# A change to a kernel

A Trainium2 kernel in raw Bass for eight cores. Each change is traced through the code before it is run; then its result is given, and at the end why.

## The inputs

From the reference program:

~~~python
kernel_name = 'mk_prb_d1_jaxref_1024_a08d0b'
def setup_inputs(seed: int = 0):
    np.random.seed(seed)
    _w = jnp.asarray
    def _L0_attn_setup():
        import jax, jax.numpy as jnp
        import numpy as np
        NUM_HEADS = 16
        PAD_ID = 0.0
        key = jax.random.key(seed)
        ks = jax.random.split(key, 9)
        B, T, C = (2, 2048, 1024)
        x = jax.random.normal(ks[0], (B, T, C), dtype=jnp.float32)
        lim = (6.0 / (C + C)) ** 0.5
        def w(k):
            return jax.random.uniform(k, (C, C), dtype=jnp.float32, minval=-lim, maxval=lim)
        def b(k):
            return jax.random.uniform(k, (C,), dtype=jnp.float32)
        return {'x': x, 'wq_w': w(ks[1]), 'wq_b': b(ks[2]), 'wk_w': w(ks[3]), 'wk_b': b(ks[4]), 'wv_w': w(ks[5]), 'wv_b': b(ks[6]), 'wo_w': w(ks[7]), 'wo_b': b(ks[8])}
    _L0_attn_in = _L0_attn_setup()
    def _L0_ffn_setup():
        import jax, jax.numpy as jnp
        import numpy as np
        B, S, D_MODEL, D_HIDDEN = (4, 2048, 1024, 4096)
        def act_quant(x):
            scale = 127.0 / jnp.clip(jnp.max(jnp.abs(x), axis=-1, keepdims=True), 1e-05)
            return jnp.clip(jnp.round(x * scale), -128, 127) / scale
        def weight_quant(w):
            scale = 1.0 / jnp.clip(jnp.mean(jnp.abs(w)), 1e-05)
            return jnp.clip(jnp.round(w * scale), -1, 1) / scale
        def bit_linear(x, w):
            xq = x + jax.lax.stop_gradient(act_quant(x) - x)
            wq = w + jax.lax.stop_gradient(weight_quant(w) - w)
            return jnp.einsum('bsd,hd->bsh', xq, wq)
        def depthwise_conv1d(x_bcl, w, b):
            y = jax.lax.conv_general_dilated(x_bcl, w, window_strides=(1,), padding=[(1, 1)], dimension_numbers=('NCH', 'OIH', 'NCH'), feature_group_count=x_bcl.shape[1])
            return y + b[None, :, None]
        key = jax.random.key(seed)
        ks = jax.random.split(key, 5)
        lim1 = 1.0 / np.sqrt(D_MODEL)
        lim2 = 1.0 / np.sqrt(D_HIDDEN)
        limc = 1.0 / np.sqrt(3.0)
        return {'x': jax.random.normal(ks[0], (B, S, D_MODEL), dtype=jnp.float32), 'w1': jax.random.uniform(ks[1], (D_HIDDEN, D_MODEL), jnp.float32, -lim1, lim1), 'conv_w': jax.random.uniform(ks[2], (D_HIDDEN, 1, 3), jnp.float32, -limc, limc), 'conv_b': jax.random.uniform(ks[3], (D_HIDDEN,), jnp.float32, -limc, limc), 'w2': jax.random.uniform(ks[4], (D_MODEL, D_HIDDEN), jnp.float32, -lim2, lim2)}
    _L0_ffn_in = _L0_ffn_setup()
    _d = {
        "L0_attn_x": _L0_attn_in["x"],
        "L0_attn_wq_w": _L0_attn_in["wq_w"],
        "L0_attn_wq_b": _L0_attn_in["wq_b"],
        "L0_attn_wk_w": _L0_attn_in["wk_w"],
        "L0_attn_wk_b": _L0_attn_in["wk_b"],
        "L0_attn_wv_w": _L0_attn_in["wv_w"],
        "L0_attn_wv_b": _L0_attn_in["wv_b"],
        "L0_attn_wo_w": _L0_attn_in["wo_w"],
        "L0_attn_wo_b": _L0_attn_in["wo_b"],
        "L0_ffn_w1": _L0_ffn_in["w1"],
        "L0_ffn_conv_w": _L0_ffn_in["conv_w"],
        "L0_ffn_conv_b": _L0_ffn_in["conv_b"],
        "L0_ffn_w2": _L0_ffn_in["w2"],
    }
    _x0 = _d["L0_attn_x"]
    _d["L0_attn_x"] = jax.random.normal(jax.random.fold_in(jax.random.key(seed), 1), (8, 2048, 1024), dtype=_x0.dtype)
    del _x0
    return _d
~~~

## The kernel

This version passes the check below. Parts that the changes do not touch are left out, as marked.

~~~python
import numpy as np
import ml_dtypes
from contextlib import ExitStack
import concourse.bass as bass
import concourse.mybir as mybir
from concourse.bass_utils import run_bass_kernel_spmd
from concourse.alu_op_type import AluOpType as OP
F32 = mybir.dt.float32
BF16 = mybir.dt.bfloat16
FP8 = mybir.dt.float8e4
I32 = mybir.dt.int32
RSEED = float(0x5F3759DF)
AF = mybir.ActivationFunctionType
AX = mybir.AxisListType.X
T, C, H, DH, DF = 2048, 1024, 16, 64, 4096
NT = T // 128
NCH = C // 128
NJC = DF // 128
NHP = H // 2
QB = 512
NQB = T // QB
TBS = 512
NTB = T // TBS
M32 = 12582912.0
M64 = 6755399441055744.0
EPS = 1e-5
# ... lines 27 to 29 left out
NP = 5
NB1 = 4
def _build():
    nc = bass.Bass("TRN2", target_bir_lowering=False)
    def din(name, shape, dt=F32):
        return nc.dram_tensor(name, list(shape), dt, kind="ExternalInput").ap()
# ... lines 36 to 45 left out
    out_d = nc.dram_tensor("out", [T, C], F32, kind="ExternalOutput").ap()
    w1q_d = nc.dram_tensor("w1q_stage", [NJC // 2, 128, 2048], FP8, kind="Internal").ap()
    w2q_d = nc.dram_tensor("w2q_stage", [NJC // 2, 128, 2048], FP8, kind="Internal").ap()
    res_d = nc.dram_tensor("res_stage", [T, C], F32, kind="Internal").ap()
    st = ExitStack()
    E = st.enter_context
    semn, cnt = {}, {}
    def sem(name):
        if name not in semn:
            semn[name] = E(nc.semaphore(name))
            cnt[name] = 0
        return semn[name]
    def inc(name, by=1):
        sem(name); cnt[name] += by
        return cnt[name]
    def val(name):
        sem(name); return cnt[name]
    identf = E(nc.sbuf_tensor("identf_s", [128, 128], F32))
    identb = E(nc.sbuf_tensor("identb_s", [128, 128], BF16))
    ones128 = E(nc.sbuf_tensor("ones128_s", [128, 128], F32))
    bqc = E(nc.sbuf_tensor("bqc", [128, 8], F32))
    bkc = E(nc.sbuf_tensor("bkc", [128, 8], F32))
    bvc = E(nc.sbuf_tensor("bvc", [128, 8], F32))
    cws = E(nc.sbuf_tensor("cws", [128, 96], F32))
    cwe = E(nc.sbuf_tensor("cwe_s", [128, 192], F32))
    cbc = E(nc.sbuf_tensor("cbc", [128, 32], F32))
    meff = E(nc.sbuf_tensor("meff", [128, 1], F32))
    meffneg = E(nc.sbuf_tensor("meffneg", [128, 1], F32))
    keep = E(nc.sbuf_tensor("keep", [128, 16], F32))
    negm = E(nc.sbuf_tensor("negm", [128, 16], F32))
    rstd = E(nc.sbuf_tensor("rstd", [128, 16], F32))
    nmr = E(nc.sbuf_tensor("nmr", [128, 16], F32))
    mvar = E(nc.sbuf_tensor("mvar", [128, 2 * 16], F32))
    mvv = mvar.ap().rearrange("p (t k) -> p t k", k=2)
    ln_w = E(nc.sbuf_tensor("ln_w", [128, 4 * 2], F32))
    shc = E(nc.sbuf_tensor("shc", [128, 16], F32))
    bst = E(nc.sbuf_tensor("bst", [128, 2 * 12], F32))
    wsum = E(nc.sbuf_tensor("wsum", [128, 2 * 32], F32))
    sw = E(nc.sbuf_tensor("sw", [128, 2], F32))
    mw = E(nc.sbuf_tensor("mw", [128, 2], F32))
    tiny = E(nc.sbuf_tensor("tiny", [128, 16], F32))
    mx4 = E(nc.sbuf_tensor("mx4", [128, 4], F32))
    rc4 = E(nc.sbuf_tensor("rc4", [128, 4], F32))
    rden = E(nc.sbuf_tensor("rden", [128, 8], F32))
    xqT = E(nc.sbuf_tensor("xqT", [128, NCH * 2048], BF16))
    xqTv = xqT.ap().rearrange("p (c t) -> p c t", c=NCH)
    att = ExitStack()
    A = att.enter_context
    xnT = A(nc.sbuf_tensor("xnT", [128, NCH * 2048], BF16))
    xnTv = xnT.ap().rearrange("p (c t) -> p c t", c=NCH)
    wv_sb = A(nc.sbuf_tensor("wv_sb", [128, 2 * 4096], BF16))
    wqk = A(nc.sbuf_tensor("wqk", [128, 4 * 1024], BF16))
    g_xh = nc.sbuf_tensor("xhead", [128, 8 * 1024], F32); xh = g_xh.__enter__()
    g_xh.__exit__(None, None, None)
    ctx = A(nc.sbuf_tensor("ctx", [128, NCH * 2048], BF16))
    ctxv = ctx.ap().rearrange("p (c t) -> p c t", c=NCH)
    strm = A(nc.sbuf_tensor("strm", [128, 4 * 1024], F32))
    g_z8 = nc.sbuf_tensor("z8", [128, 4 * 1024], FP8); z8 = g_z8.__enter__()
    g_z8.__exit__(None, None, None)
    qbuf = A(nc.sbuf_tensor("qbuf", [128, 2 * 1024], BF16))
    kT = A(nc.sbuf_tensor("kroll", [128, 2 * 2048], BF16))
    kTv = kT.ap().rearrange("p (s t) -> p s t", s=2)
    qz = A(nc.sbuf_tensor("qz", [128, 4 * 1024], BF16))
    v_sb = A(nc.sbuf_tensor("v_sb", [128, NT * H * 65], BF16))
    v_v = v_sb.ap().rearrange("p (t h d) -> p t h d", t=NT, h=H)
    probs = A(nc.sbuf_tensor("probs", [128, NP * 1024], BF16))
    cn = A(nc.sbuf_tensor("cn", [128, 2 * 512], BF16))
    cnv = cn.ap().rearrange("p (s q d) -> p s q d", s=2, q=4)
    psV = A(nc.psum_tensor("psV", [128, 1024], F32))
    psQ = A(nc.psum_tensor("psQ", [128, 1024], F32))
    psS = A(nc.psum_tensor("psS", [128, 2048], F32))
    blk = E(nc.Block())
    def on(engname, fn):
        getattr(blk, engname)(fn)
    def w_src(ch):
        if ch < W1CH:
            r, h = ch // 4, ch % 4
            return w1_d[r * 128:(r + 1) * 128, h * 1024:(h + 1) * 1024]
        return w2_d[(ch - W1CH) * 128:(ch - W1CH + 1) * 128, :]
    NW = W1CH + W2CH
    NIT = NHP * NQB
    NSTEP = NIT * NT
    HS = NT - 5
# ... lines 129 to 153 left out
    for kind, n in strm_items:
        for part in range(parts[kind]):
# ... lines 156 to 158 left out
            if kind == "x" and part == 3:
                ready_x[n] = i
            if kind == "m" and part == 0:
                ready_m = i
        acc += weight[kind]
# ... lines 164 to 170 left out
    for it in range(NIT):
# ... lines 172 to 176 left out
        if it < NIT - 2:
            big.insert(1 if it >= 4 else 0, ("q", it + 2, 0))
        for m, job in enumerate(big):
            due[job] = max(HS + 1, s0 + (0, 4, 8, 10)[m])
# ... lines 181 to 187 left out
    kinds = ["v", "v"]
    cur, nxt = None, 0
    credit = 0.0
    for step in range(HS, NSTEP):
        cap = cap_full if step < 25 * NT else cap_less
        credit = min(credit + cap[step % NT], 4.0)
        while credit > 0.3:
            if cur is None:
                ready = [jb for jb in wait_list if due[jb] <= step]
                if not ready or step < ends[-2] + evac_steps[kinds[-2]]:
                    break
                small = [jb for jb in ready if jb[0] in "txm"]
                cur, nxt = (small or ready)[0], 0
                wait_list.remove(cur)
            step_pieces[step].append((cur, nxt))
            credit -= piece_cost[cur[0]]
            nxt += 1
            if nxt == n_pieces[cur[0]]:
                ends.append(step)
                kinds.append(cur[0])
                cur = None
    assert cur is None and not wait_list, (cur, wait_list)
    first_z = min(i for i in range(NSTEP) for e in step_strm[i] if e[0] == "z")
    done_at = {jb: step for step in range(NSTEP) for jb, p in step_pieces[step]}
    assert done_at[("m", 0, 0)] < first_z and done_at[("x", NT - 1, 1)] < first_z
    assert all(done_at[("q", it, 0)] < it * NT - 2 for it in range(2, NIT))
    assert all(done_at[("k", hp, b)] < hp * 64 + 4 * b - 2 for hp in range(1, NHP) for b in range(4))
    assert all(done_at[("v", ti, q)] < q * 128 + ti - 1 for q in range(1, 4) for ti in range(NT))
    last_piece = {k: n - 1 for k, n in n_pieces.items()}
    step_jobs = {i: [j for j, p in step_pieces[i] if p == last_piece[j[0]]] for i in range(NSTEP)}
# ... lines 218 to 221 left out
    NJOB = len(jobs)
    J_QKV = max(n for n, j in enumerate(jobs) if j[0] in "kqv") + 1
    J_X = max(n for n, j in enumerate(jobs) if j[0] == "x") + 1
# ... lines 225 to 228 left out
    def slot(j):
        n = jidx[j] % 2
        return psQ[:, n * 512:(n + 1) * 512]
    loads = [e for e in strm_items if e[0] in "wxz"]
    lidx = {e: n for n, e in enumerate(loads)}
    def strm_slot(e):
        b = lidx[e] % 4
        return strm[:, b * 1024:(b + 1) * 1024]
    def a_sync(q):
# ... lines 238 to 243 left out
        def z_store(ch):
# ... lines 245 to 247 left out
            if ch < W1CH:
# ... lines 249 to 251 left out
                src = src.rearrange("p (j m) -> p j m", j=4)
            else:
                m = ch - W1CH
                dst = w2q_d[m // 2, :, (m % 2) * 1024:(m % 2 + 1) * 1024]
            q.dma_start(out=dst, in_=src).then_inc(sem(f"wqst{b}"), 16)
        for n, (kind, m) in enumerate(loads):
            b = n % 4
            if n >= 4:
                q.wait_ge(sem("sm_done"), n - 3)
            src = x_d[m * 128:(m + 1) * 128, :] if kind == "x" else w_src(m)
            q.dma_start(out=strm[:, b * 1024:(b + 1) * 1024],
                        in_=src).then_inc(sem(f"sm_l{b}"), 16)
            if n >= 4 and loads[n - 4][0] == "z":
                z_store(loads[n - 4][1])
        for ch in range(NW - 4, NW):
            z_store(ch)
    on("sync", a_sync)
    WQST = 16 * (NW // 4)
    def a_gload(g):
# ... lines 271 to 274 left out
        def dep(instr):
            instr.then_inc(sem("gv"), 1)
            gv[0] += 1
            g.wait_ge(sem("gv"), gv[0])
        def rsqrt(p):
            cols = slice(2 * p, 2 * p + 2)
            ve, y, a, b = (ln_w[:, 2 * k:2 * k + 2] for k in range(4))
            g.wait_ge(sem("ln_v"), 2 * (p + 1))
            dep(g.tensor_scalar(ve, mvv[:, cols, 1], EPS, None, OP.add))
            dep(g.tensor_scalar(y.bitcast(I32), ve.bitcast(I32), -0.5, RSEED, OP.mult, OP.add))
            for r in range(3):
# ... lines 286 to 290 left out
            dep(g.tensor_tensor(rstd[:, cols], y, a, OP.mult))
            dep(g.tensor_scalar(negm[:, cols], mvv[:, cols, 0], -1.0, None, OP.mult))
            g.tensor_tensor(nmr[:, cols], negm[:, cols], rstd[:, cols],
                            OP.mult).then_inc(sem("ln_s"), 1)
# ... lines 295 to 319 left out
    def a_scalar_consts(s):
        s.dma_start(out=identb[:], in_=idb_d[:]).then_inc(sem("cstb"), 16)
        for dst, src in [(bqc[:], bq_d[:]), (bkc[:], bk_d[:])]:
            s.dma_start(out=dst, in_=src).then_inc(sem("cstq"), 16)
    on("scalar", a_scalar_consts)
    CST = 16 * 6
    def a_scalar(s):
        def norm(i):
            if i % 2 == 0:
                s.wait_ge(sem("ln_s"), i // 2 + 1)
            if i >= 2:
                s.wait_ge(sem("ln_t"), 2 * (i - 1))
            b = i % 2
            s.activation(out=qbuf[:, b * 1024:(b + 1) * 1024],
                         in_=xh[:, (i % 8) * 1024:(i % 8 + 1) * 1024],
                         func=AF.Identity, bias=nmr[:, i:i + 1],
                         scale=rstd[:, i:i + 1]).then_inc(sem("ln_x"), 1)
        def tile_evac(i):
            for half in range(2):
                n = 2 * i + half
                s.wait_ge(sem("ln_t"), n + 1)
                s.activation(out=xnTv[:, 4 * half:4 * half + 4, i * 128:(i + 1) * 128],
                             in_=psS[:, 1024 + half * 512:1536 + half * 512].rearrange(
                                 "p (c t) -> p c t", c=4),
                             func=AF.Identity).then_inc(sem("ln_e"), 1)
        def exps(i):
            s.wait_ge(sem("p_s"), i + 1)
            if i >= NP:
                s.wait_ge(sem("p_pv"), i - NP + 1)
            b = 0 if i < HS else i % 2
            s.activation(out=probs[:, (i % NP) * 1024:(i % NP + 1) * 1024],
                         in_=psS[:, b * 1024:(b + 1) * 1024],
                         func=AF.Exp, scale=0.125, bias=-B0).then_inc(sem("p_e"), 1)
# ... lines 353 to 362 left out
    def a_tensor(t):
# ... lines 364 to 377 left out
        def piece(job, p):
            kind, a, b = job
            if p == 0 and jidx[job] >= 2:
                t.wait_ge(sem("pq_ev"), jidx[job] - 1)
            ps = slot(job)
# ... lines 383 to 412 left out
            elif kind == "x":
                t.wait_ge(sem("xq_w"), a + 1)
                for j in range(4):
                    o = (a % 2) * 1024 + (4 * b + j) * 128
                    mm = t.matmul(ps[:, j * 128:(j + 1) * 128], qbuf[:, o:o + 128], identb[:],
                                  start=True, stop=True)
            else:
                t.wait_ge(sem("ws_r"), 1)
                mm = t.matmul(ps[:, 0:2], ones128[:], tiny[:, 2:4], start=True, stop=True)
            if p == last_piece[kind]:
                mm.then_inc(sem("pq_pe"), 1)
        def scores(g):
# ... lines 425 to 430 left out
            elif g > HS:
                t.wait_ge(sem("p_e"), g - 1)
            b = 0 if g < HS else g % 2
            if kc == 0:
                t.wait_ge(sem("pq_ev"), jidx[("q", it, 0)] + 1)
            if it % NQB == 0 and kc % 4 == 0:
                t.wait_ge(sem("pq_ev"), jidx[("k", hp, kc // 4)] + 1)
            for hh in range(2):
# ... lines 439 to 443 left out
        def pv(g):
# ... lines 445 to 449 left out
            for hh in range(2):
                if kc == 0 and it >= 1:
                    t.wait_ge(sem("cn_w"), 2 * (it - 1) + hh + 1)
                for qt in range(4):
                    o = (g % NP) * 1024 + hh * 512 + qt * 128
                    mm = t.matmul(psV[:, hh * 512 + qt * 65:hh * 512 + (qt + 1) * 65],
                                  probs[:, o:o + 128], v_v[:, kc, 2 * hp + hh, :],
                                  start=(kc == 0 and qt == 0), stop=(kc == NT - 1),
                                  skip_group_check=True)
            mm.then_inc(sem("p_pv"), 1)
# ... lines 460 to 479 left out
    def a_vector(v):
# ... lines 481 to 484 left out
        v.wait_ge(sem("p0v"), 2)
        v.tensor_scalar(tiny[:, 1:2], tiny[:, 0:1], 2.0 ** 30, None,
                        OP.mult).then_inc(sem("p0v"), 1)
        v.wait_ge(sem("p0v"), 3)
        v.tensor_scalar(meff[:], tiny[:, 1:2], M64, M32,
                        OP.mult, OP.add).then_inc(sem("p0v"), 1)
        v.wait_ge(sem("p0v"), 4)
        v.tensor_scalar(meffneg[:], meff[:], -1.0, None, OP.mult).then_inc(sem("p0v"), 1)
        v.wait_ge(sem("p0v"), 5)
        dv = [0]
        def dep(instr):
            instr.then_inc(sem("dv"), 1)
            dv[0] += 1
        def stats(i):
            b = i % 8
            c = lambda j, k: bst[:, (i % 2) * 12 + j:(i % 2) * 12 + k]
            xt = xh[:, b * 1024:(b + 1) * 1024]
            v.wait_ge(sem(f"x_l{b}"), 16 * (i // 8 + 1))
            v.bn_stats(c(0, 6), xt[:, 0:512])
            dep(v.bn_stats(c(6, 12), xt[:, 512:1024]))
            v.wait_ge(sem("dv"), dv[0])
            dep(v.bn_aggr(mvar[:, 2 * i:2 * i + 2], c(0, 12)))
            v.wait_ge(sem("dv"), dv[0])
            v.tensor_scalar(keep[:, i:i + 1], xt[:, 0:1], mvar[:, 2 * i:2 * i + 1], 0.0,
                            OP.subtract, OP.not_equal).then_inc(sem("ln_v"), 1)
        def evac(job):
            kind, a, b = job
            ps = slot(job)
            v.wait_ge(sem("pq_pe"), jidx[job] + 1)
            if kind == "k":
                if a >= 2:
                    v.wait_ge(sem("p_s"), 64 * (a - 1))
                v.tensor_scalar(kTv[:, a % 2, b * 512:(b + 1) * 512], ps, bkc[:, a:a + 1], None,
                                OP.add).then_inc(sem("pq_ev"), 1)
            elif kind == "q":
                hp, o = a // NQB, (a % 4) * 1024
                if a == 0:
                    v.wait_ge(sem("qz0"), 1)
                if a >= 4:
                    v.wait_ge(sem("p_s"), NT * (a - 3))
                v.tensor_scalar(qz[0:64, o:o + 512], ps[0:64, :], bqc[0:64, hp:hp + 1], None,
                                OP.add)
                v.tensor_scalar(qz[64:128, o + 512:o + 1024], ps[64:128, :],
                                bqc[64:128, hp:hp + 1], None, OP.add).then_inc(sem("pq_ev"), 1)
            elif kind == "v":
                v.tensor_scalar(v_v[:, a, 4 * b:4 * b + 4, 0:64],
                                ps[:, 0:256].rearrange("p (h d) -> p h d", h=4),
                                keep[:, a:a + 1], None, OP.mult)
                v.tensor_copy(v_v[:, a, 4 * b:4 * b + 4, 64:65],
                              keep[:, a:a + 1].unsqueeze(1).to_broadcast([128, 4, 1])
                              ).then_inc(sem("pq_ev"), 1)
            elif kind == "t":
                hp, qb = a // NQB, a % NQB
                v.tensor_scalar(ctxv[:, hp, qb * 512:(qb + 1) * 512], ps, bvc[:, hp:hp + 1], None,
                                OP.add).then_inc(sem("pq_ev"), 1)
            elif kind == "x":
                v.tensor_copy(xqTv[:, 4 * b:4 * b + 4, a * 128:(a + 1) * 128],
                              ps.rearrange("p (c t) -> p c t", c=4)).then_inc(sem("pq_ev"), 1)
            else:
                v.tensor_scalar(mw[:], ps[:, 0:2], 1.0 / (C * DF), 1e-5,
                                OP.mult, OP.max).then_inc(sem("pq_ev"), 1)
                v.wait_ge(sem("pq_ev"), jidx[job] + 1)
                v.reciprocal(sw[:], mw[:])
                v.tensor_scalar(cws[:], cws[:], mw[:, 0:1], None, OP.mult)
                v.tensor_scalar(cwe[:], cwe[:], mw[:, 0:1], None,
                                OP.mult).then_inc(sem("wmv"), 1)
        def norm(it):
# ... lines 552 to 565 left out
        def strm_wait(e):
            n = lidx[e]
            v.wait_ge(sem(f"sm_l{n % 4}"), 16 * (n // 4 + 1))
        def strm_task(kind, n, part):
# ... lines 570 to 573 left out
            elif kind == "x":
# ... lines 575 to 582 left out
                elif part == 2:
                    v.wait_ge(sem("dv"), dv[0])
                    dep(v.tensor_scalar(tiny[:, 6:7], tiny[:, 5:6], 1e-5, None, OP.max))
                    v.wait_ge(sem("dv"), dv[0])
                    v.tensor_scalar(tiny[:, 7:8], tiny[:, 6:7], 1.0 / 127.0, None, OP.mult)
                    dep(v.reciprocal(tiny[:, 8:9], tiny[:, 6:7]))
                    v.wait_ge(sem("dv"), dv[0])
                    dep(v.tensor_scalar(tiny[:, 9:10], tiny[:, 8:9], 127.0, None, OP.mult))
                else:
                    v.wait_ge(sem("dv"), dv[0])
                    v.tensor_scalar(xt, xt, tiny[:, 9:10], meff[:, 0:1],
                                    OP.mult, OP.add).then_inc(sem("xq_a"), 1)
                    v.wait_ge(sem("xq_a"), 2 * n + 2)
                    if n < 2:
                        v.wait_ge(sem("ln_t"), 2 * NT)
                    else:
                        v.wait_ge(sem("pq_pe"), jidx[("x", n - 2, 1)] + 1)
                    xqv = v.tensor_scalar(qbuf[:, (n % 2) * 1024:(n % 2 + 1) * 1024], xt,
# ... lines 601 to 603 left out
            elif kind == "m":
                v.wait_ge(sem("sm_done"), lidx[("w", NW - 1)] + 1)
                v.reduce_sum(tiny[:, 2:3], wsum[:, 0:W1CH], axis=AX)
                v.reduce_sum(tiny[:, 3:4], wsum[:, W1CH:NW], axis=AX).then_inc(sem("ws_r"), 1)
            else:
                wt = strm_slot((kind, n))
                if part == 0:
                    strm_wait((kind, n))
                    v.wait_ge(sem("wmv"), 1)
                    sc = sw[:, 0:1] if n < W1CH else sw[:, 1:2]
                    v.tensor_scalar(wt, wt, sc, 1.0, OP.mult, OP.min).then_inc(sem("wz"), 1)
                elif part == 1:
                    v.wait_ge(sem("wz"), 2 * n + 1)
                    v.tensor_scalar(wt, wt, -1.0, meff[:, 0:1],
                                    OP.max, OP.add).then_inc(sem("wz"), 1)
                else:
                    v.wait_ge(sem("wz"), 2 * n + 2)
                    if n < 4:
                        v.wait_ge(sem("pq_pe"), J_X)
                    else:
                        v.wait_ge(sem(f"wqst{n % 4}"), 16 * (n // 4))
                    v.tensor_scalar(z8[:, (n % 4) * 1024:(n % 4 + 1) * 1024], wt,
                                    meffneg[:, 0:1], None, OP.add, saturate=False).then_inc(
                                        sem("wqv"), 1)
                    v.engine_nop().then_inc(sem("sm_done"), 1)
        for i in range(NT + 4):
            if i < NT:
                stats(i)
            if i == 4:
                v.wait_ge(sem("cstq"), 16 * 2)
            if 3 <= i:
                for job in head_after[i - 3]:
                    evac(job)
        v.wait_ge(sem("cst"), CST)
        for i in range(HS, NSTEP):
            it, s = divmod(i, NT)
            if s == 1 and it >= 1:
                norm(it - 1)
            for kind, n, part in step_strm[i]:
                strm_task(kind, n, part)
            for job in step_jobs[i]:
                evac(job)
        norm(NIT - 1)
        evac(("t", NIT - 1, 0))
    on("vector", a_vector)
    att.close()
    psA = E(nc.psum_tensor("psA", [128, 2048], F32))
    psC = E(nc.psum_tensor("psC", [128, 1536], F32))
    psX = E(nc.psum_tensor("psX", [128, 512], F32))
    NHR = 52
    NHQ = 4
    NB2 = 6
    LAG = 6
    NPAIR = (NTB - 1) * NJC
    NM2 = NPAIR + NJC
    g_wo = nc.sbuf_tensor("wo_bf", [128, 8 * 1024], BF16); wo_bf = g_wo.__enter__()
    g_wo.__exit__(None, None, None)
    hq = E(nc.sbuf_tensor("hq", [128, NHQ * 512], BF16))
    w2q_sb = E(nc.sbuf_tensor("w2q_sb", [128, NB2 * 2048], FP8))
    xarea = E(nc.sbuf_tensor("xarea", [128, 4 * 1024], F32))
    xb = xarea[:, 0:3 * 1024]
    bob = xarea[:, 3 * 1024:4 * 1024]
    xo = xarea
    w1q_sb = E(nc.sbuf_tensor("w1q_sb", [128, NB1 * 2048], FP8))
    ab = E(nc.sbuf_tensor("ab", [128, 4 * 512], F32))
    u_sb = E(nc.sbuf_tensor("u_sb", [128, 3 * 512], F32))
    shb_sb = E(nc.sbuf_tensor("shb_sb", [128, 512], F32))
    h_act = E(nc.sbuf_tensor("h_act", [128, NHR * 512], F32))
    amw = E(nc.sbuf_tensor("amw", [128, 2 * 512], F32))
    dg = amw[:, 512:1024]
    edge = E(nc.sbuf_tensor("edge", [128, NJC * 6], F32))
    def mbank(g):
        return psC[:, (g % 3) * 512:(g % 3) * 512 + 512]
    def gbank(k, j):
        if k == 2 * NTB - 1:
            return psX[:, 0:512] if j == 3 else psC[:, j * 512:(j + 1) * 512]
        return psA[:, j * 512:(j + 1) * 512]
    def h_slot(g):
        return (g + 16) % NHR
    def h_unit(r):
        if r >= NPAIR:
            o = h_slot(r) * 512
            return h_act[:, o:o + 512]
        tb, half, p = r // 32, (r % 32) // 16, r % 16
        o = h_slot(tb * NJC + 2 * p) * 512
        return h_act[:, o:o + 1024].rearrange("p (j t) -> p j t", j=2)[
            :, :, half * 256:(half + 1) * 256]
    def shb_unit(r):
        if r >= NPAIR:
            return shb_sb[:]
        half = (r % 32) // 16
        return shb_sb[:, half * 256:(half + 1) * 256].unsqueeze(1).to_broadcast([128, 2, 256])
    def hq_unit(r):
        o = (r % NHQ) * 512
        if r >= NPAIR:
            return hq[:, o:o + 512]
        return hq[:, o:o + 512].rearrange("p (j t) -> p j t", j=2)
    def w2_load_of(r):
        return r if r < NPAIR else NPAIR + (r - NPAIR) // 2
    def w2_step_after(n):
        return n + 1 if n < NPAIR else NPAIR + 2 * (n - NPAIR) + 2
    NW2 = NPAIR + NJC // 2
    def p5_gload(g):
        g.wait_ge(sem("pq_pe"), J_QKV)
        for cc in range(NCH):
            g.dma_start(out=wo_bf[:, cc * 1024:(cc + 1) * 1024],
                        in_=wo_d[cc * 128:(cc + 1) * 128, :]).then_inc(sem("pj_wo"), 16)
            inc("pj_wo", 16)
    on("gpsimd", p5_gload)
    PJWO = val("pj_wo")
    def p5_gpsimd(g):
        g.wait_ge(sem("pj_bob"), 16)
        for ti in range(NT):
# ... lines 717 to 721 left out
        for r in range(NM2):
            g.wait_ge(sem("f_chs"), min(r // NJC, NTB - 1) + 1)
            if r >= 2:
                g.wait_ge(sem("f_q"), r - 1)
            g.tensor_tensor(h_unit(r), h_unit(r), shb_unit(r), OP.mult).then_inc(sem("f_qa"), 1)
    on("gpsimd", p5_gpsimd)
    def p5_scalar(s):
# ... lines 729 to 731 left out
        def center_tap(tb, jc):
# ... lines 733 to 737 left out
            if g >= 3:
                s.wait_ge(sem("f_si"), g - 2)
            lo, hi = (1 if tb >= 1 else 0), (511 if 1 <= tb < NTB - 1 else 512)
            if tb >= 1:
                e = jc * 6 + 2 * tb - 2
# ... lines 743 to 750 left out
        def silu_one(tb, jc):
            g = tb * NJC + jc
            s.wait_ge(sem("f_cv"), g + 1)
            if g >= NHR:
                tp, jp = divmod(g - NHR, NJC)
                s.wait_ge(sem("f_q"), 32 * tp + 16 + jp // 2 + 1)
            o = h_slot(g) * 512
            s.activation(out=h_act[:, o:o + 512], in_=u_sb[:, (g % 3) * 512:(g % 3 + 1) * 512],
                         func=AF.Silu, bias=cbc[:, jc:jc + 1]).then_inc(sem("f_si"), 1)
        def abs_one(tb, jc):
            g = tb * NJC + jc
            s.wait_ge(sem("f_si"), g + 1)
            if g >= 4:
                s.wait_ge(sem("f_am"), g // 2 - 1)
            o = h_slot(g) * 512
            s.activation(out=ab[:, (g % 4) * 512:(g % 4 + 1) * 512], in_=h_act[:, o:o + 512],
                         func=AF.Abs).then_inc(sem("f_ab"), 1)
        def scale_rows(tb):
            s.wait_ge(sem("f_chb"), tb + 1)
            if tb >= 1:
                s.wait_ge(sem("f_qa"), tb * NJC)
            s.activation(out=shb_sb[:], in_=psX[:, 0:512],
                         func=AF.Identity).then_inc(sem("f_chs"), 1)
        NG = NTB * NJC
        for g in range(NG + 3):
            tb, jc = divmod(g, NJC)
            if 1 <= tb < NTB and jc == 5:
                scale_rows(tb - 1)
            if g < NG:
# ... lines 780 to 786 left out
    def p5_tensor(t):
        def proj(ti):
            for co in range(2):
                n = ti * 2 + co
                if n >= 4:
                    t.wait_ge(sem("pj_ev"), n - 3)
                for cc in range(NCH):
                    mm = t.matmul(psA[:, (n % 4) * 512:(n % 4) * 512 + 512],
                                  ctxv[:, cc, ti * 128:(ti + 1) * 128],
                                  wo_bf[:, cc * 1024 + co * 512:cc * 1024 + (co + 1) * 512],
                                  start=(cc == 0), stop=(cc == NCH - 1))
                mm.then_inc(sem("pj_o"), 1)
        def mm1(tb, jc):
            g = tb * NJC + jc
            n, b = g // 2, (g // 2) % NB1
            t.wait_ge(sem(f"f_w1l{b}"), 16 * (n // NB1 + 1))
            o = b * 2048 + (g % 2) * 128
            if g >= 3:
                t.wait_ge(sem("f_cv"), g - 2)
            for cc in range(NCH):
                mm = t.matmul(mbank(g),
                              w1q_sb[:, o + cc * 256:o + cc * 256 + 128],
                              xqTv[:, cc, tb * 512:tb * 512 + 512],
                              start=(cc == 0), stop=(cc == NCH - 1))
            if tb == 0:
                if jc >= 1:
                    t.wait_ge(sem("f_e"), jc)
                for cc in range(NCH):
                    halo = xqT[:, cc * 2048 + 511:cc * 2048 + 511 + 1536].rearrange(
                        "p (b w) -> p b w", b=3)[:, :, 0:2]
                    mm = t.matmul(psX[:, jc * 6:jc * 6 + 6],
                                  w1q_sb[:, o + cc * 256:o + cc * 256 + 128],
                                  halo, start=(cc == 0), stop=(cc == NCH - 1))
            mm.then_inc(sem("f_m1"), 1)
        def mm2_one(k, r, j, jc, col):
            o = (r % NHQ) * 512 + col
            w = (w2_load_of(r) % NB2) * 2048 + (jc % 2) * 1024 + (j % 2) * 512
            return t.matmul(gbank(k, j), hq[:, o:o + 128], w2q_sb[:, w:w + 512],
                            start=(jc == 0), stop=(jc == NJC - 1))
        def w2_wait(r):
            n = w2_load_of(r)
            t.wait_ge(sem(f"f_w2l{n % NB2}"), 16 * (n // NB2 + 1))
        def mm2_pair(r):
            k, p = r // 16, r % 16
            t.wait_ge(sem("f_q"), r + 1)
            w2_wait(r)
            if p in (0, 15):
                for j in range(4):
                    if p == 0 and k >= 1:
                        t.wait_ge(sem("f_fin"), 4 * (k - 1) + j + 1)
                    for m in range(2):
                        mm = mm2_one(k, r, j, 2 * p + m, m * 256 + (j // 2) * 128)
                    if p == 15 and j < 3:
                        mm.then_inc(sem("f_bk"), 1)
            else:
                for m in range(2):
                    for j in range(4):
                        mm = mm2_one(k, r, j, 2 * p + m, m * 256 + (j // 2) * 128)
            mm.then_inc(sem("f_m2"), 1)
        def chain_max(tb):
            t.wait_ge(sem("f_cha"), tb + 1)
            if tb >= 1:
                t.wait_ge(sem("f_chs"), tb)
            for j in range(4):
                mm = t.transpose(psX[:, j * 128:(j + 1) * 128],
                                 amw[:, j * 128:(j + 1) * 128], identf[:])
            mm.then_inc(sem("f_cht"), 1)
        def chain_rows(tb):
            t.wait_ge(sem("f_chd"), 4 * (tb + 1))
            for j in range(4):
                mm = t.matmul(psX[:, j * 128:(j + 1) * 128], ones128[:],
                              dg[:, j * 128:(j + 1) * 128], start=True, stop=True)
            mm.then_inc(sem("f_chb"), 1)
        t.wait_ge(sem("p_e"), NSTEP)
        mm1(0, 0)
        j_t = ("t", NIT - 1, 0)
        t.wait_ge(sem("pq_ev"), jidx[j_t] - 1)
        t.wait_ge(sem("cn_w"), 2 * NIT)
        for j in range(4):
            mm = t.matmul(slot(j_t)[:, j * 128:(j + 1) * 128], cnv[:, (NIT - 1) % 2, j, :],
                          identb[:], start=True, stop=True)
        mm.then_inc(sem("pq_pe"), 1)
        mm1(0, 1)
        t.wait_ge(sem("pq_ev"), NJOB)
        t.wait_ge(sem("pj_wo"), PJWO)
        for ti in range(NT):
            proj(ti)
            for jc in (2 * ti + 2, 2 * ti + 3):
                if jc < NJC:
                    mm1(0, jc)
        for tb in range(1, NTB):
            for jc in range(NJC):
                mm1(tb, jc)
                r = (tb - 1) * NJC + jc - LAG
                if r == 0:
                    t.wait_ge(sem("pj_ev"), 2 * NT)
                if r >= 0:
                    mm2_pair(r)
                if jc == 3:
                    chain_max(tb - 1)
                if jc == 4:
                    chain_rows(tb - 1)
        for r in range(NPAIR - LAG, NPAIR):
            mm2_pair(r)
            if r == NPAIR - 3:
                chain_max(NTB - 1)
            if r == NPAIR - 1:
                chain_rows(NTB - 1)
        t.wait_ge(sem("f_chs"), NTB)
        t.wait_ge(sem("f_cv"), NTB * NJC)
        k6, k7 = 2 * NTB - 2, 2 * NTB - 1
        for jc in range(NJC - 4):
            r = NPAIR + jc
            t.wait_ge(sem("f_q"), r + 1)
            w2_wait(r)
            for j in range(4):
                if jc == 0:
                    t.wait_ge(sem("f_fin"), 4 * (k6 - 1) + j + 1)
                mm2_one(k6, r, j, jc, (j // 2) * 128)
            for j in range(4):
                mm = mm2_one(k7, r, j, jc, 256 + (j // 2) * 128)
            mm.then_inc(sem("f_m2"), 1)
        for jc in range(NJC - 4, NJC):
            t.wait_ge(sem("f_q"), NPAIR + jc + 1)
            w2_wait(NPAIR + jc)
        for k, col in ((k6, 0), (k7, 256)):
            for j in range(4):
                for jc in range(NJC - 4, NJC):
                    mm = mm2_one(k, NPAIR + jc, j, jc, col + (j // 2) * 128)
                mm.then_inc(sem("f_bk"), 1)
    on("tensor", p5_tensor)
    def p5_vector(v):
        v.wait_ge(sem("wmv"), 1)
        def evac(ti):
            b = ti % 3
            for co in range(2):
                n = ti * 2 + co
                v.wait_ge(sem("pj_o"), n + 1)
                v.wait_ge(sem("pj_xb"), ti + 1)
                dst = xb[:, b * 1024 + co * 512:b * 1024 + (co + 1) * 512]
                v.tensor_tensor(dst, psA[:, (n % 4) * 512:(n % 4) * 512 + 512], dst,
                                OP.add).then_inc(sem("pj_ev"), 1)
        def conv(tb, jc):
            g = tb * NJC + jc
            ub = g % 3
            ps = mbank(g)
            ua = u_sb[:, ub * 512:(ub + 1) * 512]
            if tb == 0:
                v.wait_ge(sem("f_m1"), g + 1)
                v.tensor_tensor(edge[:, jc * 6:jc * 6 + 6], psX[:, jc * 6:jc * 6 + 6],
                                cwe[:, jc * 6:jc * 6 + 6], OP.mult).then_inc(sem("f_e"), 1)
            v.wait_ge(sem("f_c1"), g + 1)
            v.scalar_tensor_tensor(ua[:, 1:512], ps[:, 0:511], cws[:, jc * 3:jc * 3 + 1],
                                   ua[:, 1:512], OP.mult, OP.add).then_inc(sem("f_o2"), 1)
            v.wait_ge(sem("f_o2"), g + 1)
            tap3 = v.scalar_tensor_tensor(ua[:, 0:511], ps[:, 1:512],
                                          cws[:, jc * 3 + 2:jc * 3 + 3],
                                          ua[:, 0:511], OP.mult, OP.add)
            if tb >= 1:
                tap3.then_inc(sem("f_cv"), 1)
            else:
                tap3.then_inc(sem("f_o3"), 1)
                v.wait_ge(sem("f_o3"), g + 1)
                v.wait_ge(sem("f_e"), jc + 1)
                v.tensor_tensor(ua[:, 511:512], ua[:, 511:512],
                                edge[:, jc * 6 + 1:jc * 6 + 2], OP.add).then_inc(sem("f_cv"), 1)
        def amax(tb, p):
            n = tb * 16 + p
            v.wait_ge(sem("f_ab"), 2 * n + 2)
            pair = ab[:, (n % 2) * 1024:(n % 2 + 1) * 1024]
            if p == 0:
                if tb >= 1:
                    v.wait_ge(sem("f_chb"), tb)
                v.tensor_copy(amw[:], pair).then_inc(sem("f_am"), 1)
            else:
                v.wait_ge(sem("f_am"), n)
                v.tensor_tensor(amw[:], amw[:], pair, OP.max).then_inc(sem("f_am"), 1)
        def amax_fold(tb):
            v.wait_ge(sem("f_am"), 16 * tb + 16)
            v.tensor_tensor(amw[:, 0:512], amw[:, 0:512], amw[:, 512:1024],
                            OP.max).then_inc(sem("f_cha"), 1)
        def chain(tb):
            v.wait_ge(sem("f_cht"), tb + 1)
            v.reduce_max(mx4[:], psX[:, 0:512].rearrange("p (j t) -> p j t", j=4),
                         axis=AX).then_inc(sem("f_v"), 1)
            v.wait_ge(sem("f_v"), 4 * tb + 1)
            v.tensor_scalar(mx4[:], mx4[:], 1e-5, None, OP.max).then_inc(sem("f_v"), 1)
            v.wait_ge(sem("f_v"), 4 * tb + 2)
            v.reciprocal(rc4[:], mx4[:]).then_inc(sem("f_v"), 1)
            v.tensor_scalar(shc[:, tb * 4:tb * 4 + 4], mx4[:], 1.0 / 127.0, mw[:, 1:2],
                            OP.mult, OP.mult).then_inc(sem("f_v"), 1)
            v.wait_ge(sem("f_v"), 4 * tb + 4)
            for j in range(4):
                v.tensor_scalar(dg[:, j * 128:(j + 1) * 128], identf[:], rc4[:, j:j + 1],
                                127.0, OP.mult, OP.mult).then_inc(sem("f_chd"), 1)
        def rnd(r):
            v.wait_ge(sem("f_qa"), r + 1)
            if r >= NHQ:
                v.wait_ge(sem("f_m2"), r - NHQ + 1)
            v.tensor_scalar(hq_unit(r), h_unit(r), meff[:, 0:1], meffneg[:, 0:1],
                            OP.add, OP.add).then_inc(sem("f_q"), 1)
        def finals(k):
            tb, half = k // 2, k % 2
            for j in range(4):
                if k >= 2 * NTB - 2:
                    v.wait_ge(sem("f_bk"), 3 * (2 * NTB - 2) + 4 * (k % 2) + j + 1)
                elif j < 3:
                    v.wait_ge(sem("f_bk"), 3 * k + j + 1)
                else:
                    v.wait_ge(sem("f_m2"), 16 * (k + 1))
                b = (k % 2) * 2 + j // 2
                if j % 2 == 0:
                    v.wait_ge(sem(f"f_xl{b}"), 16 * (k // 2 + 1))
                ti = tb * 4 + half * 2 + j // 2
                osl = xo[:, b * 1024 + (j % 2) * 512:b * 1024 + (j % 2) * 512 + 512]
                v.scalar_tensor_tensor(osl, gbank(k, j), shc[:, ti:ti + 1], osl,
                                       OP.mult, OP.add).then_inc(sem("f_fin"), 1)
        for ti in range(NT):
            for jc in (2 * ti, 2 * ti + 1):
                conv(0, jc)
                if jc >= 5 and jc % 2 == 1:
                    amax(0, (jc - 5) // 2)
            evac(ti)
        for tb in range(1, NTB):
            for jc in range(NJC):
                if jc == 21:
                    finals(2 * tb - 2)
                if jc == 5 and tb >= 2:
                    finals(2 * tb - 3)
                r = (tb - 1) * NJC + jc - LAG + 1
                if r >= 0:
                    rnd(r)
                conv(tb, jc)
                if jc == 0:
                    amax(tb - 1, 14)
                if jc == 2:
                    amax(tb - 1, 15)
                    amax_fold(tb - 1)
                if jc == 3:
                    chain(tb - 1)
                if jc >= 5 and jc % 2 == 1:
                    amax(tb, (jc - 5) // 2)
        for r in range(NPAIR - LAG + 1, NPAIR):
            rnd(r)
            if r == NPAIR - LAG + 1:
                amax(NTB - 1, 14)
            if r == NPAIR - LAG + 2:
                amax(NTB - 1, 15)
                amax_fold(NTB - 1)
            if r == NPAIR - 3:
                chain(NTB - 1)
        finals(2 * NTB - 3)
        for jc in range(NJC):
            rnd(NPAIR + jc)
        finals(2 * NTB - 2)
        finals(2 * NTB - 1)
    on("vector", p5_vector)
    def p5_sync(q):
        def x_load(ti):
            b = ti % 3
            if ti >= 3:
                q.wait_ge(sem(f"pj_st{b}"), 16 * (ti // 3))
            q.dma_start(out=xb[:, b * 1024:(b + 1) * 1024],
                        in_=x_d[ti * 128:(ti + 1) * 128, :]).then_inc(sem(f"pj_xl{b}"), 16)
        def res_store(ti):
            b = ti % 3
            q.wait_ge(sem("pj_ev"), 2 * ti + 2)
            q.dma_start(out=res_d[ti * 128:(ti + 1) * 128, :],
                        in_=xb[:, b * 1024:(b + 1) * 1024]).then_inc(sem(f"pj_st{b}"), 16)
            inc(f"pj_st{b}", 16)
        def w1_load(n):
            b = n % NB1
            if n >= NB1:
                q.wait_ge(sem("f_m1"), 2 * (n - NB1) + 2)
            q.dma_start(out=w1q_sb[:, b * 2048:(b + 1) * 2048],
                        in_=w1q_d[n % (NJC // 2)]).then_inc(sem(f"f_w1l{b}"), 16)
        def w2_load(n):
            if n >= NB2:
                q.wait_ge(sem("f_m2"), w2_step_after(n - NB2))
            q.dma_start(out=w2q_sb[:, (n % NB2) * 2048:(n % NB2 + 1) * 2048],
                        in_=w2q_d[n % 16]).then_inc(sem(f"f_w2l{n % NB2}"), 16)
        def xr_load(k):
            for m in range(2):
                b = (k % 2) * 2 + m
                if k >= 2:
                    q.wait_ge(sem(f"f_st{b}"), 16 * (k // 2))
                ti = 2 * k + m
                q.dma_start(out=xo[:, b * 1024:(b + 1) * 1024],
                            in_=res_d[ti * 128:(ti + 1) * 128, :]).then_inc(sem(f"f_xl{b}"), 16)
        def out_store(k):
            for m in range(2):
                b = (k % 2) * 2 + m
                ti = 2 * k + m
                q.wait_ge(sem("f_fin"), 4 * k + 2 * m + 2)
                q.dma_start(out=out_d[ti * 128:(ti + 1) * 128, :],
                            in_=xo[:, b * 1024:(b + 1) * 1024]).then_inc(sem(f"f_st{b}"), 16)
                inc(f"f_st{b}", 16)
        q.wait_ge(sem("pq_pe"), J_QKV)
        q.dma_start(out=bob, in_=bob_d[:]).then_inc(sem("pj_bob"), 16)
        for ti in range(3):
            x_load(ti)
        q.wait_ge(sem("wqv"), NW)
        for b in range(4):
            q.wait_ge(sem(f"wqst{b}"), WQST)
        for n in range(NB1):
            w1_load(n)
        for ti in range(NT):
            res_store(ti)
            w1_load(ti + NB1)
            if ti >= 1 and ti + 2 < NT:
                x_load(ti + 2)
        q.wait_ge(sem("pj_o"), 2 * NT)
        NW1 = NTB * NJC // 2
        for i in range(NJC, NTB * NJC):
            n = i // 2 + NB1
            if i % 2 == 1 and n < NW1:
                w1_load(n)
            if NJC <= i < NJC + NB2:
                w2_load(i - NJC)
            if i == NJC + 4:
                for b in range(3):
                    q.wait_ge(sem(f"pj_st{b}"), val(f"pj_st{b}"))
                xr_load(0)
                xr_load(1)
            r = i - NJC - LAG
            if r >= 0:
                w2_load(r + NB2)
                k = r // 16
                if k >= 1 and r % 16 == 3:
                    out_store(k - 1)
                if k >= 1 and r % 16 == 10 and k + 1 < 2 * NTB - 2:
                    xr_load(k + 1)
        for n in range(NPAIR - LAG + NB2, NW2):
            w2_load(n)
            if n == NPAIR + NB2 + 1:
                out_store(2 * NTB - 3)
                xr_load(2 * NTB - 2)
            if n == NPAIR + NB2 + 6:
                xr_load(2 * NTB - 1)
        out_store(2 * NTB - 2)
        out_store(2 * NTB - 1)
        for b in range(4):
            q.wait_ge(sem(f"f_st{b}"), val(f"f_st{b}"))
    on("sync", p5_sync)
    st.close()
    return nc
_NC_CACHE = [None]
def kernel(L0_attn_x, L0_attn_wq_w, L0_attn_wq_b, L0_attn_wk_w, L0_attn_wk_b,
           L0_attn_wv_w, L0_attn_wv_b, L0_attn_wo_w, L0_attn_wo_b,
           L0_ffn_w1, L0_ffn_conv_w, L0_ffn_conv_b, L0_ffn_w2):
    f32 = lambda a: np.ascontiguousarray(np.asarray(a, dtype=np.float32))
    x = f32(L0_attn_x)
    def colswizzle(w, nb, bw):
        wt = np.asarray(w, dtype=np.float32).T
        return np.ascontiguousarray(
            wt.reshape(8, 128, nb, bw).transpose(2, 1, 0, 3).reshape(nb, 128, 8 * bw))
    wq_t = colswizzle(L0_attn_wq_w, 8, 128)
    wk_t = colswizzle(L0_attn_wk_w, 8, 128)
    wv_t = colswizzle(L0_attn_wv_w, 4, 256)
    wo_t = f32(np.asarray(L0_attn_wo_w).T)
# ... lines 1147 to 1154 left out
    cwe = f32(np.tile(cw.reshape(128, 32, 3)[:, :, (0, 2)], (1, 1, 3)).reshape(128, 192))
    ones128 = np.ones((128, 128), dtype=np.float32)
    identf = np.eye(128, dtype=np.float32)
    identb = np.eye(128, dtype=ml_dtypes.bfloat16)
    if _NC_CACHE[0] is None:
        _NC_CACHE[0] = _build()
    nc = _NC_CACHE[0]
# ... lines 1162 to 1170 left out
~~~

## The check

Each version is built for the chip and then run in the instruction-level simulator with its race detector on. The run must end, and the outputs must be finite and agree with the reference within bounds. A version can fail by a data race, a semaphore race, a deadlock, NaN or inf, wrong values, a read of memory that it has not written, or a refusal by the build. The simulator fills memory that was never written with NaN and refuses most reads of bytes that still belong to an earlier tile.

## Change 1, to the kernel above

~~~diff
--- before.py
+++ after.py
@@ -654,8 +654,20 @@
     NHQ = 4
     NB2 = 6
     LAG = 6
+    LAG_END = 10
     NPAIR = (NTB - 1) * NJC
     NM2 = NPAIR + NJC
+    R_END = NPAIR - LAG_END
+    step_at, nr = {}, 0
+    for g in range(NJC + LAG, NTB * NJC):
+        if g // NJC < NTB - 1 or g % NJC not in (23, 25, 27, 29):
+            step_at[g] = nr
+            nr += 1
+    assert nr == R_END
+    step_at[NTB * NJC] = R_END
+    NPT = 12
+    m1_after = [range(2 + (5 * ti + 1) // 2, 2 + (5 * ti + 6) // 2) for ti in range(NPT)]
+    assert m1_after[NPT - 1].stop == NJC
     g_wo = nc.sbuf_tensor("wo_bf", [128, 8 * 1024], BF16); wo_bf = g_wo.__enter__()
     g_wo.__exit__(None, None, None)
     hq = E(nc.sbuf_tensor("hq", [128, NHQ * 512], BF16))
@@ -869,39 +881,51 @@
         mm1(0, 1)
         t.wait_ge(sem("pq_ev"), NJOB)
         t.wait_ge(sem("pj_wo"), PJWO)
-        for ti in range(NT):
+        for ti in range(NPT):
             proj(ti)
-            for jc in (2 * ti + 2, 2 * ti + 3):
-                if jc < NJC:
-                    mm1(0, jc)
+            for jc in m1_after[ti]:
+                mm1(0, jc)
         for tb in range(1, NTB):
             for jc in range(NJC):
+                if tb == 1 and NPT + jc < NT:
+                    proj(NPT + jc)
                 mm1(tb, jc)
-                r = (tb - 1) * NJC + jc - LAG
+                r = step_at.get(tb * NJC + jc)
                 if r == 0:
                     t.wait_ge(sem("pj_ev"), 2 * NT)
-                if r >= 0:
+                if r is not None:
                     mm2_pair(r)
                 if jc == 3:
                     chain_max(tb - 1)
                 if jc == 4:
                     chain_rows(tb - 1)
-        for r in range(NPAIR - LAG, NPAIR):
+        for r in range(R_END, NPAIR):
             mm2_pair(r)
-            if r == NPAIR - 3:
+            if r == R_END + 4:
                 chain_max(NTB - 1)
-            if r == NPAIR - 1:
+            if r == R_END + 6:
                 chain_rows(NTB - 1)
         t.wait_ge(sem("f_chs"), NTB)
         t.wait_ge(sem("f_cv"), NTB * NJC)
         k6, k7 = 2 * NTB - 2, 2 * NTB - 1
-        for jc in range(NJC - 4):
+        for jc in range(2):
             r = NPAIR + jc
             t.wait_ge(sem("f_q"), r + 1)
             w2_wait(r)
             for j in range(4):
+                mm2_one(k7, r, j, jc, 256 + (j // 2) * 128)
+        for jc in range(2):
+            r = NPAIR + jc
+            for j in range(4):
                 if jc == 0:
                     t.wait_ge(sem("f_fin"), 4 * (k6 - 1) + j + 1)
+                mm = mm2_one(k6, r, j, jc, (j // 2) * 128)
+            mm.then_inc(sem("f_m2"), 1)
+        for jc in range(2, NJC - 4):
+            r = NPAIR + jc
+            t.wait_ge(sem("f_q"), r + 1)
+            w2_wait(r)
+            for j in range(4):
                 mm2_one(k6, r, j, jc, (j // 2) * 128)
             for j in range(4):
                 mm = mm2_one(k7, r, j, jc, 256 + (j // 2) * 128)
@@ -1001,21 +1025,23 @@
                 osl = xo[:, b * 1024 + (j % 2) * 512:b * 1024 + (j % 2) * 512 + 512]
                 v.scalar_tensor_tensor(osl, gbank(k, j), shc[:, ti:ti + 1], osl,
                                        OP.mult, OP.add).then_inc(sem("f_fin"), 1)
-        for ti in range(NT):
-            for jc in (2 * ti, 2 * ti + 1):
+        for ti in range(NPT + 1):
+            for jc in (m1_after[ti - 1] if ti >= 1 else range(2)):
                 conv(0, jc)
                 if jc >= 5 and jc % 2 == 1:
                     amax(0, (jc - 5) // 2)
-            evac(ti)
+            if ti < NPT:
+                evac(ti)
         for tb in range(1, NTB):
             for jc in range(NJC):
-                if jc == 21:
-                    finals(2 * tb - 2)
-                if jc == 5 and tb >= 2:
-                    finals(2 * tb - 3)
-                r = (tb - 1) * NJC + jc - LAG + 1
-                if r >= 0:
+                r = step_at.get(tb * NJC + jc)
+                if r is not None and r % 16 == 15:
+                    finals(r // 16)
+                r = step_at.get(tb * NJC + jc + 1)
+                if r is not None:
                     rnd(r)
+                if tb == 1 and NPT + jc < NT:
+                    evac(NPT + jc)
                 conv(tb, jc)
                 if jc == 0:
                     amax(tb - 1, 14)
@@ -1026,17 +1052,19 @@
                     chain(tb - 1)
                 if jc >= 5 and jc % 2 == 1:
                     amax(tb, (jc - 5) // 2)
-        for r in range(NPAIR - LAG + 1, NPAIR):
+        for r in range(R_END + 1, NPAIR):
             rnd(r)
-            if r == NPAIR - LAG + 1:
+            if r == R_END + 1:
                 amax(NTB - 1, 14)
-            if r == NPAIR - LAG + 2:
+            if r == R_END + 4:
                 amax(NTB - 1, 15)
                 amax_fold(NTB - 1)
-            if r == NPAIR - 3:
+            if r == R_END + 6:
                 chain(NTB - 1)
+        rnd(NPAIR)
+        rnd(NPAIR + 1)
         finals(2 * NTB - 3)
-        for jc in range(NJC):
+        for jc in range(2, NJC):
             rnd(NPAIR + jc)
         finals(2 * NTB - 2)
         finals(2 * NTB - 1)
@@ -1090,9 +1118,13 @@
             q.wait_ge(sem(f"wqst{b}"), WQST)
         for n in range(NB1):
             w1_load(n)
+        n = NB1
         for ti in range(NT):
             res_store(ti)
-            w1_load(ti + NB1)
+            units = m1_after[ti].start if ti < NPT else NJC
+            while 2 * (n - NB1) + 2 <= units:
+                w1_load(n)
+                n += 1
             if ti >= 1 and ti + 2 < NT:
                 x_load(ti + 2)
         q.wait_ge(sem("pj_o"), 2 * NT)
@@ -1108,15 +1140,15 @@
                     q.wait_ge(sem(f"pj_st{b}"), val(f"pj_st{b}"))
                 xr_load(0)
                 xr_load(1)
-            r = i - NJC - LAG
-            if r >= 0:
+            r = step_at.get(i)
+            if r is not None:
                 w2_load(r + NB2)
                 k = r // 16
                 if k >= 1 and r % 16 == 3:
                     out_store(k - 1)
                 if k >= 1 and r % 16 == 10 and k + 1 < 2 * NTB - 2:
                     xr_load(k + 1)
-        for n in range(NPAIR - LAG + NB2, NW2):
+        for n in range(R_END + NB2, NW2):
             w2_load(n)
             if n == NPAIR + NB2 + 1:
                 out_store(2 * NTB - 3)
~~~

### Trace

1. Hunks in order.
 - Constants: `LAG_END`, `R_END`, `step_at`, `NPT`, `m1_after`; no storage.
 - Tensor: 12 projections are interleaved with block 0 and `proj(12..15)` move into block 1; `mm2_pair` follows `step_at`; `chain_max`/`chain_rows` of the last block move; the tail runs k7 before k6 for jc 0 and 1 (psC, psX, psA, `f_m2`).
 - Vector: `conv`/`evac` order, `finals` keyed on r, last `amax`/`chain` moved, `rnd(96)` and `rnd(97)` placed ahead of `finals(5)`.
 - Sync: `w1_load` is paced by a while loop; `w2_load`, `out_store` and `xr_load` follow `step_at`.

2. Tables. NTB=4, NJC=32, NPAIR=96, so R_END=86. The g range 38..127 has 90 entries; removing 119, 121, 123 and 125 leaves 86, so the assert holds. Values: 38→0, 118→80, 120→81, 122→82, 124→83, 126→84, 127→85, 128→86. Up to g=118 this equals the old `g-38`. `m1_after` starts are 2, 5, 7, 10, 12, ..., 30, and the stop of each is the next start; the last stop is 2+30=32. Units 2..31 each appear once.

3. Block 0 between tensor and vector. Tensor: mm1 0, 1, proj 0, mm1 2, 3, 4, proj 1, mm1 5, 6, proj 2. Vector: conv 0, 1, evac 0, conv 2, 3, 4, evac 1, conv 5, 6. Can they block each other? `mm1(0,jc)` waits `f_e` ≥ jc, from conv jc-1, and `f_cv` ≥ g-2. At mm1 5 that is conv 4, ahead of evac 1, and everything vector does before it needs only proj 0 and mm1 0..4. The engines list the work in one order, and `proj` waits `pj_ev` ≥ n-3, two tiles back. At the end, vector's ti=12 runs conv 30, 31; then evac 12 stands ahead of conv 32 just as proj 12 stands ahead of mm1 32. No cycle in this phase.

4. `w1_load` pacing. After `res_store(0)` units=2: n=4 needs 2, so it is loaded; n=5 needs 4 and stays. ti=1, units 5: n=5. ti=11, units 30: up to n=18. ti=12, units 32: n=19, then nothing. The later loop's first load is i=33, n=20: contiguous. Each needs `f_m1` ≤ units, reached before proj(ti). Tensor needs pair 17 at most before proj(15) is out (mm1 32..34 use pairs 16, 17), so the sync wait `pj_o` ≥ 32 cannot starve it. Slot reuse still waits `f_m1`.

5. Do projections in block 1 read reused memory? The order of allocation puts `hq` (4096 B) and `w2q_sb` (12288 B) exactly on `wo_bf` (16384 B), and `h_act` starts at byte 57344 of the freed area, where `ctx` (32768 B) starts.
 - `w2_load` comes after `pj_o` ≥ 32.
 - The first `hq` write, `rnd(0)`, needs `f_qa`, hence `f_chs`, hence `chain_rows(0)` after mm1(1,4), behind proj(15).
 - `h_slot(g)=(g+16)%52` gives slots 16..51 to g=0..35; `ctx` covers slots 0..15, first written by silu 36. That waits `f_cv` ≥ 37; conv 36 follows `evac(15)` on vector, which waited `pj_o` ≥ 32. The read of `ctx` is therefore complete with a margin of one unit.

6. PSUM and staging for the moved projections. psA is next written by `mm2_pair(0)` behind `t.wait_ge(sem("pj_ev"), 2 * NT)`. `xr_load(1)` overwrites `bob`; it stands behind all `pj_st` waits, behind `evac(15)`, which waited `pj_xb` ≥ 16. The gpsimd lines that raise `pj_xb` are left out; their loop is not changed.

7. `h_act` reuse under the slower steps. Silu(g) waits `f_q` ≥ 32tp+16+jp//2+1, and conv g needs silu g-3, because `center_tap` waits `f_si` ≥ g-2. Conv 119 needs silu 116, `f_q` 81: vector has done rnd 81, count 82. Conv 120: 81. Conv 122: silu 119 needs 82, have 83. Conv 124: silu 121 needs 83, have 84. Conv 126: 84, have 86. Silu 127 needs 86, rnd 85, done at g=126. The skipped steps do not starve scalar.

8. `rnd` against tensor. Vector at g issues `rnd(step_at[g+1])`, waiting `f_m2` ≥ r-3. At g=125, rnd 84 needs pair 80, issued at tensor g=118. At g=127, rnd 86 needs pair 82, at g=122. `finals(r//16)` fires for r=15, 31, 47, 63, 79; g=117 gives finals 4, the former jc=21. Positions are unchanged and finals 5 remains in the tail.

9. Last chain. Vector: rnd 87, amax 14, rnd 88..90, amax 15 and fold, rnd 91, 92, chain. Tensor: pairs 86..90, `chain_max`, pairs 91, 92, `chain_rows`. `chain` waits `f_cht`, raised after pair 90; rnd 92 needs `f_m2` ≥ 89. `chain_rows` waits `f_chd` 16 and vector is then free. Abs 127 waits `f_am` ≥ 62, met by amax 13 at jc=31. `scale_rows(3)` would need `f_qa` ≥ 96; gpsimd unit 95 needs `f_q` ≥ 94, i.e. rnd 93, whose `f_m2` ≥ 90 is already met. The chain resolves.

10. Tail with k7 first. k7 writes psC banks and psX after `f_chs` ≥ 4 and `f_cv` ≥ 128, which end scalar's and vector's reads there. `finals(5)` reads psA at that time, other banks, as the Trainium skill's PSUM page demands. k6 jc 0 waits `f_fin` 21..24 bank by bank. Is there a circle through rnd 97? It needs `f_m2` ≥ 94 and `f_qa` ≥ 98; gpsimd unit 97 needs `f_q` ≥ 96. None of these needs k6 or k7. `f_m2` rises only after k6's jc, later than k7's reads, so rnd 100 (`f_m2` ≥ 97) and `w2_load(102)` (≥ 98) do not overwrite operands still in use. `start=(jc==0)` is issued first in each bank, and each bank holds one group. `f_bk` ends at 18+8=26, as `finals` expects.

11. Sync tail. Inside the loop `w2_load(r + NB2)` covers 6..91, then `range(92, 112)`. `out_store(4)` comes at r=83, i=124; `xr_load(5)` at r=74, so `finals(5)` has its tile before tensor waits on it. At n=103 the load waits `f_m2` ≥ 100, which needs finals 5 but not `out_store(5)`. `xr_load(6)` and `(7)` find their stores issued.

12. Weighing. No cycle, unordered access or changed arithmetic shows. The riskiest new access is proj(12..15) reading `ctx` and `wo_bf` during block 1; `v.wait_ge(sem("pj_o"), n + 1)` in `evac(15)` ahead of conv 36, and `q.wait_ge(sem("pj_o"), 2 * NT)`, close it. The left-out gpsimd and scalar lines are the remaining doubt. The forecast is a pass.

Verdict before the run: it passes the check (chance of passing: 91 in 100).

### Result

The version passed the check. It also gave the right result on a Trainium2 chip.

## Why change 1 passed

A near version deadlocked:

~~~text
DeadlockException: Deadlock detected!
simulate(): machine quiescent with 5 timeline(s) still parked — deadlock:
  Core 0: DVE waits for PE, PE waits for DVE.
  Core 0: DVE is stuck at I-18687 (EventSemaphore, just before kernel.py:1026): f_bk (Sem182) is 12 and must be >= 13. PE I-16906 (Matmult, kernel.py:836) would add 1, but comes 43 instructions after I-16863, where PE is stuck; 13 more instructions would add to it.
  Core 0: PE is stuck at I-16863 (EventSemaphore, just before kernel.py:836): f_q (Sem157) is 77 and must be >= 78. DVE I-18699 (TensorScalarPtr, kernel.py:1010) would add 1, but comes 12 instructions after I-18687, where DVE is stuck; 50 more instructions would add to it.
[cut]
~~~

From that version to this one:

~~~diff
--- before.py
+++ after.py
@@ -661,5 +661,5 @@
     step_at, nr = {}, 0
     for g in range(NJC + LAG, NTB * NJC):
-        if g // NJC < NTB - 1 or g % NJC not in (8, 14, 20, 26):
+        if g // NJC < NTB - 1 or g % NJC not in (23, 25, 27, 29):
             step_at[g] = nr
             nr += 1
@@ -1035,8 +1035,7 @@
         for tb in range(1, NTB):
             for jc in range(NJC):
-                if jc == 21:
-                    finals(2 * tb - 2)
-                if jc == 5 and tb >= 2:
-                    finals(2 * tb - 3)
+                r = step_at.get(tb * NJC + jc)
+                if r is not None and r % 16 == 15:
+                    finals(r // 16)
                 r = step_at.get(tb * NJC + jc + 1)
                 if r is not None:
~~~

The easiest place to break is vector's `finals(4)` in the last block, a circle between `f_bk` and `f_q`. `finals(4)` first waits `f_bk` ≥ 3*4+0+1 = 13, raised by pair 79 (`p == 15`). On tensor, pair 79 waits `f_q` ≥ 80, so `rnd(79)` must precede `finals(4)` on vector.

Here `if r is not None and r % 16 == 15:` fires at g=117, where `step_at[117]` is 79. At g=116 vector had already issued `rnd(step_at[117])`, that is `rnd(79)`, so `f_q` can reach 80.

The near version skipped jc 8, 14 and 20 before jc 21, so `step_at[117]` was 76, yet `if jc == 21:` still called `finals(2 * tb - 2)`. Vector had run only up to `rnd(76)`. The message fits exactly: `f_bk` "is 12 and must be >= 13", while tensor is stuck with `f_q` "is 77 and must be >= 78", needing `rnd(77)` behind vector's wait.

The new skip set (23, 25, 27, 29) lies wholly after jc 21, and the `finals` condition follows r. By the code, either edit alone breaks this particular circle; neither alone was run. The rule comes from the wait counts in the code, and the message confirms it.

The trace in hindsight. The forecast was right. Step 8 decided it, on step 2's table: it put finals 4 at g=117 with r=79. It closed partly on "Positions are unchanged" and never set `f_bk` ≥ 13 against `rnd(79)` at g=116, the very circle in the message, so that point was only half argued; step 12 named the `proj(12..15)` reads of `ctx` and `wo_bf`, not this circle, as the riskiest.



Step 6's `bob` argument leans on left-out gpsimd lines and step 9's `scale_rows(3)` on a left-out scalar call site. The passing run and the right result on the chip settle those doubts for this version, as well as step 10's k7-before-k6 tail and step 5's reuse of `ctx` and `wo_bf`.

To carry over. When a change drops steps from an interleaved schedule, recompute at each fixed-index wait which producer steps its own engine has already issued; here each `finals(k)` must stay behind the `rnd` of its group's last pair.
